# Expert FFN tile loop: reordered weight splitting, row turning and prefetch, with exact wait counts and a fourth b2 buffer

A Trainium2 kernel in raw Bass, reviewed for correctness before it was run.

## The reference

~~~python
import numpy as np
import jax
import jax.numpy as jnp
def _softmax(x, axis=-1):
    return jax.nn.softmax(x, axis=axis)
def _gelu(x):
    return jax.nn.gelu(x, approximate=True)
def _silu(x):
    return jax.nn.silu(x)
def _sigmoid(x):
    return jax.nn.sigmoid(x)
def _layernorm(x, axis=-1, eps=1e-05):
    m = jnp.mean(x, axis=axis, keepdims=True)
    v = jnp.var(x, axis=axis, keepdims=True)
    return (x - m) / jnp.sqrt(v + eps)
def _scatter_add(tgt, idx, src, axis=0):
    return tgt.at[idx].add(src)
def _segment_sum(src, seg, n):
    return jax.ops.segment_sum(src, seg, n)
kernel_name = 'mk_xattn_ffn_d1_seqx_r4_7b0150'
def setup_inputs(seed: int=0):
    np.random.seed(seed)
    _w = jnp.asarray
    def _rec_inputs():
        import jax
        import jax.numpy as jnp
        _rk = jax.random.key(seed)
        x = 7.22e-05 + 1 * jax.random.normal(jax.random.fold_in(_rk, 1), (8, 256, 256), jnp.float32)
        _lenS = 256 - jax.random.randint(jax.random.fold_in(_rk, 7), (8,), 0, max(1, 256 // 4) + 1, jnp.int32)
        _lenS2 = 256 - jax.random.randint(jax.random.fold_in(_rk, 8), (8,), 0, max(1, 256 // 4) + 1, jnp.int32)
        _ctx_1024P = jax.random.normal(jax.random.fold_in(_rk, 11), (8, 16, 256), jnp.float32)
        _ctx_1024c = jax.random.dirichlet(jax.random.fold_in(_rk, 511), 0.3 * jnp.ones((16,), jnp.float32), (8, 256))
        _ctx_1024t = jnp.einsum('bsk,bkd->bsd', _ctx_1024c, _ctx_1024P)
        _ctx_1024t = _ctx_1024t * jax.lax.rsqrt(jnp.mean(jnp.square(_ctx_1024t)) + 1e-12) * 0.953939
        ctx_1024 = 4.13588e-05 + 0.999923 * (_ctx_1024t + 0.3 * jax.random.normal(jax.random.fold_in(_rk, 611), (8, 256, 256), jnp.float32))
        _validS = jnp.arange(256)[None, :] < _lenS[:, None]
        _validS2 = jnp.arange(256)[None, :] < _lenS2[:, None]
        _causal = jnp.tril(jnp.ones((256, 256), dtype=bool))
        mask_BxS2_bf1 = jnp.ones((8, 256), dtype=bool)
        mask_BxSxS2_bf1 = jnp.ones((8, 256, 256), dtype=bool)
        return (x, ctx_1024, mask_BxS2_bf1, mask_BxSxS2_bf1)
    x, ctx_1024, mask_BxS2_bf1, mask_BxSxS2_bf1 = _rec_inputs()
    def _L0_xattn_setup():
        import jax, jax.numpy as jnp
        import numpy as np
        N, L, E, H = (4, 512, 256, 16)
        D = E // H
        key = jax.random.key(seed)
        ks = jax.random.split(key, 8)
        s = 1.0 / np.sqrt(E)
        return {'Q': jax.random.normal(ks[0], (N, L, E), jnp.float32), 'K': jax.random.normal(ks[1], (N, L, E), jnp.float32), 'V': jax.random.normal(ks[2], (N, L, E), jnp.float32), 'Wq': jax.random.normal(ks[3], (E, E), jnp.float32) * s, 'Wk': jax.random.normal(ks[4], (E, E), jnp.float32) * s, 'Wv': jax.random.normal(ks[5], (E, E), jnp.float32) * s, 'Wo': jax.random.normal(ks[6], (E, E), jnp.float32) * s, 'bo': jax.random.normal(ks[7], (E,), jnp.float32) * s, 'padding_mask': jnp.ones((N, L), dtype=bool), 'attention_mask': jnp.ones((N, L, L), dtype=bool)}
    _L0_xattn_all = _L0_xattn_setup()
    _L0_xattn_in = {k: v for k, v in _L0_xattn_all.items() if k in ('Wq', 'Wk', 'Wv', 'Wo', 'bo')}
    del _L0_xattn_all
    def _L0_ffn_setup():
        import jax, jax.numpy as jnp
        import numpy as np
        D_MODEL = 256
        N_EXPERTS = 8
        TOP_K = 2
        FFN_HIDDEN = 4 * D_MODEL
        key = jax.random.key(seed)
        ks = jax.random.split(key, 6)
        def xavier(k, shape):
            fan_in, fan_out = (shape[-2], shape[-1])
            lim = jnp.sqrt(6.0 / (fan_in + fan_out))
            return jax.random.uniform(k, shape, jnp.float32, -lim, lim)
        x = jax.random.normal(ks[0], (4, 512, D_MODEL), jnp.float32)
        w_gate = xavier(ks[1], (N_EXPERTS, D_MODEL))
        W1 = xavier(ks[2], (N_EXPERTS, D_MODEL, FFN_HIDDEN))
        b1 = jnp.zeros((N_EXPERTS, FFN_HIDDEN), jnp.float32)
        W2 = xavier(ks[3], (N_EXPERTS, FFN_HIDDEN, D_MODEL))
        b2 = jnp.zeros((N_EXPERTS, D_MODEL), jnp.float32)
        return {'x': x, 'w_gate': w_gate, 'W1': W1, 'b1': b1, 'W2': W2, 'b2': b2}
    _L0_ffn_all = _L0_ffn_setup()
    _L0_ffn_in = {k: v for k, v in _L0_ffn_all.items() if k in ('w_gate', 'W1', 'b1', 'W2', 'b2')}
    del _L0_ffn_all
    return {'x': x, 'ctx_1024': ctx_1024, 'mask_BxS2_bf1': mask_BxS2_bf1, 'mask_BxSxS2_bf1': mask_BxSxS2_bf1, 'L0_xattn_Wq': _L0_xattn_in['Wq'], 'L0_xattn_Wk': _L0_xattn_in['Wk'], 'L0_xattn_Wv': _L0_xattn_in['Wv'], 'L0_xattn_Wo': _L0_xattn_in['Wo'], 'L0_xattn_bo': _L0_xattn_in['bo'], 'L0_ffn_w_gate': _L0_ffn_in['w_gate'], 'L0_ffn_W1': _L0_ffn_in['W1'], 'L0_ffn_b1': _L0_ffn_in['b1'], 'L0_ffn_W2': _L0_ffn_in['W2'], 'L0_ffn_b2': _L0_ffn_in['b2']}
def reference(x, ctx_1024, mask_BxS2_bf1, mask_BxSxS2_bf1, L0_xattn_Wq, L0_xattn_Wk, L0_xattn_Wv, L0_xattn_Wo, L0_xattn_bo, L0_ffn_w_gate, L0_ffn_W1, L0_ffn_b1, L0_ffn_W2, L0_ffn_b2):
    import jax
    import jax.numpy as jnp
    def _L0_xattn_ref(Q, K, V, Wq, Wk, Wv, Wo, bo, padding_mask, attention_mask):
        import jax, jax.numpy as jnp
        import numpy as np
        N, L, E, H = (4, 512, 256, 16)
        D = E // H
        n, lq, e = Q.shape
        q = jnp.einsum('nle,fe->nlf', Q, Wq).reshape(n, lq, H, D).transpose(0, 2, 1, 3)
        k = jnp.einsum('nle,fe->nlf', K, Wk).reshape(n, -1, H, D).transpose(0, 2, 1, 3)
        v = jnp.einsum('nle,fe->nlf', V, Wv).reshape(n, -1, H, D).transpose(0, 2, 1, 3)
        attn = jnp.einsum('nhqd,nhkd->nhqk', q, k) / jnp.sqrt(jnp.asarray(D, q.dtype))
        neg_inf = jnp.asarray(-jnp.inf, attn.dtype)
        attn = jnp.where(padding_mask[:, None, :, None], attn, neg_inf)
        attn = jnp.where(attention_mask[:, None], attn, neg_inf)
        p = jax.nn.softmax(attn, axis=-1)
        out = jnp.einsum('nhqk,nhkd->nhqd', p, v)
        out = out.transpose(0, 2, 1, 3).reshape(n, lq, e)
        return jnp.einsum('nle,fe->nlf', out, Wo) + bo
    def _L0_ffn_ref(x, w_gate, W1, b1, W2, b2):
        import jax, jax.numpy as jnp
        import numpy as np
        D_MODEL = 256
        N_EXPERTS = 8
        TOP_K = 2
        FFN_HIDDEN = 4 * D_MODEL
        B, S, D = x.shape
        flat_x = x.reshape(-1, D)
        gate = jax.nn.softmax(flat_x @ w_gate.T, axis=-1)
        topk_scores, topk_idx = jax.lax.top_k(gate, TOP_K)
        cw = (jax.nn.one_hot(topk_idx, N_EXPERTS, dtype=flat_x.dtype) * topk_scores[..., None]).sum(axis=1)
        h = jax.nn.gelu(jnp.einsum('td,edh->teh', flat_x, W1) + b1, approximate=False)
        y = jnp.einsum('teh,ehd->ted', h, W2) + b2
        out = jnp.einsum('ted,te->td', y, cw)
        return out.reshape(B, S, D)
    x = x + _L0_xattn_ref(_layernorm(x, axis=-1), ctx_1024, ctx_1024, L0_xattn_Wq, L0_xattn_Wk, L0_xattn_Wv, L0_xattn_Wo, L0_xattn_bo, mask_BxS2_bf1, mask_BxSxS2_bf1)
    x = x + _L0_ffn_ref(_layernorm(x, axis=-1), L0_ffn_w_gate, L0_ffn_W1, L0_ffn_b1, L0_ffn_W2, L0_ffn_b2)
    return x
_drawn_inputs = setup_inputs
def setup_inputs(seed=0):
    import zlib
    import numpy as np
    out = dict(_drawn_inputs(seed))
    spreads = {'L0_ffn_b1': (0.0, 0.1), 'L0_ffn_b2': (0.0, 0.1)}
    factors = {}
    for name, (base, spread) in spreads.items():
        noise = np.random.default_rng([zlib.crc32(name.encode()), seed]).standard_normal(out[name].shape)
        drawn = base * np.exp(spread * noise) if base else spread * noise
        out[name] = jnp.asarray(drawn.astype(out[name].dtype))
    for name, factor in factors.items():
        out[name] = (out[name] * factor).astype(out[name].dtype)
    return out
~~~

## The kernel before

This version passed the check below.

Parts that the change does not touch are left out, as marked.

~~~python
from contextlib import ExitStack
import numpy as np
import concourse.bass as bass
from concourse import mybir
F32 = mybir.dt.float32
F32R = mybir.dt.float32r
BF16 = mybir.dt.bfloat16
U8 = mybir.dt.uint8
I32 = mybir.dt.int32
I16 = mybir.dt.int16
ALU = mybir.AluOpType
ACT = mybir.ActivationFunctionType
AX = mybir.AxisListType
P = 128
LN_EPS = 1e-5
BIG = 2.0 ** 100
FAR = 2.0 ** 17
class Step:
    def __init__(self, ctx, nc, name, by=1):
        self.sem, self.by, self.count, self.waited = ctx.enter_context(nc.semaphore(name)), by, 0, {}
    def did(self, instruction):
        instruction.then_inc(self.sem, self.by)
        self.count += self.by
def need(engine, step, count=None):
    count = step.count if count is None else count
    if count > step.waited.get(engine, 0):
        engine.wait_ge(step.sem, count)
# ... lines 28 to 57 left out
def build(nc, x, ctxT, pad, pad_c_in, mask, maskT, WqT_in, WkT_in, WvT_in, WoT_in, bo, wgT_in, W1, b1T_in, W2, b2, out):
    pe, dve, act, pool, sp = nc.tensor, nc.vector, nc.scalar, nc.gpsimd, nc.sync
    NB, L, E = x.shape
    NE, _, F = W1.shape
    D = 16
    H = E // D
    TT = L // P
    KC = E // P
    NT = NB * TT
    HALF = 4 * D
    MQ = H * HALF // P
    MF = F // P
    OQ = 4
    OS = P // OQ
    SCALE = 1.0 / float(np.sqrt(D))
    TS = 256
    TOP = 2
    REGION = NT * P + TS
    EXTRA = (TOP * NT * P - NE) // TS
    NTILE = NE + EXTRA
    MORE = NT * P // TS - 1
    assert TT == 2 and KC == 2 and H == 16 and MQ == 8
    x_d = x.rearrange("n (t p) e -> n p t e", p=P)
    c_d = ctxT.rearrange("n (k p) l -> n p k l", p=P)
# ... lines 82 to 84 left out
    lists = nc.dram_tensor("lists", [NE * REGION, E], F32, kind="Internal").ap()
    results = nc.dram_tensor("results", [NTILE * TS, E], F32, kind="Internal").ap()
    top = ExitStack()
    with top:
        def step(name, by=1):
            return Step(top, nc, name, by)
        def sb(ctx, name, shape, dt=F32):
            return ctx.enter_context(nc.sbuf_tensor(name, shape, dt))
        ident = sb(top, "ident", [P, P])
        x2 = sb(top, "x2", [P, NT, E])
        b1T = sb(top, "b1T", [P, NE * MF])
        less = sb(top, "less", [P, NE, NE])
        base = sb(top, "base", [P, NE])
# ... lines 98 to 103 left out
        w1_in = [sb(top, "w1_in0", [P, KC, F])]
        w2_in = [sb(top, "w2_in0", [P, MF, E])]
        A = ExitStack()
        bank = [A.enter_context(nc.psum_tensor(f"bank{i}", [P, 512], F32)) for i in range(8)]
        s1_bank, s2_bank, pv_bank = bank[0:2], bank[2:4], bank[4]
        MISC = (5, 6, 7)
# ... lines 110 to 135 left out
        Q = [sb(A, f"Q{i}", [P, MQ, L], F32R) for i in range(3)]
        K = [sb(A, f"K{i}", [P, MQ, L], F32R) for i in range(3)]
        V = [sb(A, f"V{i}", [P, TT, H, OS]) for i in range(3)]
# ... lines 139 to 170 left out
        ld_w.did(act.dma_start(b1T[:], b1T_in))
        ld_w.did(act.dma_start(bo_b[:], bo.rearrange("(o e) -> o e", o=1).to_broadcast([P, E])))
        ld_w.did(act.dma_start(pad_c[:], pad_c_in))
        ld_w.did(act.dma_start(pad_r[:].rearrange("p n l -> p (n l)"), pad.rearrange("(o n) l -> o (n l)", o=1)
                               .to_broadcast([P, NB * L])))
        made = {}
        def load(n):
# ... lines 178 to 223 left out
        need(dve, dve_c)
        dve_c.did(dve.tensor_scalar(sel[:], rows16[:].rearrange("p (h o) -> p h o", o=1).to_broadcast([P, H, P]),
                                    rowsm[:], None, ALU.mult))
        features = ident[:].rearrange("p (s o d) -> p s o d", o=1, d=D).to_broadcast([P, P // D, 2, D])
        for part in range(2):
            for other in range(2):
# ... lines 230 to 289 left out
        OT = [[sb(A, f"OT{i}{q}", [P, L]) for q in range(H // OQ)] for i in range(2)]
# ... lines 291 to 312 left out
        def turn_rows(source, src, tag, dst):
# ... lines 314 to 327 left out
            if len(dst) == 2:
                parts(v, dst[0][:], dst[1][:])
            else:
                act_misc.did(act.activation(dst[0][:], v, ACT.Copy))
            give(b)
# ... lines 333 to 345 left out
        def product(o, lhs, rhs):
# ... lines 347 to 349 left out
            return i
        def norm(n, which, src, dst, last_read):
            need(dve, pool_ln)
            for t in range(TT):
                dve_ln.did(dve.bn_stats(stats[which][:, t], src[:, t]))
            yield
            need(dve, dve_ln)
            for t in range(TT):
                dve_ln.did(dve.bn_aggr(mv[which][:, t], stats[which][:, t]))
            need(pool, dve_ln)
            pool_ln.did(pool.tensor_scalar(ve[which][:], mv[which][:, :, 1], LN_EPS, None, ALU.add))
            need(pool, pool_ln)
            pool_ln.did(pool.tensor_tensor(rstd[which][:], ve[which][:], half[:], ALU.pow))
            here = pool_ln.count
            yield
# ... lines 365 to 367 left out
            for t in range(TT):
                dve_ln.did(dve.tensor_scalar(dst[:, t], src[:, t], mv[which][:, t, 0:1], rstd[which][:, t:t + 1],
                                             ALU.subtract, ALU.mult))
            here = ((dve_ln, dve_ln.count),)
            yield
            made[("xn", "x2n")[which], n] = here
        def norm1(n):
            need(dve, ld_x[n % 2])
# ... lines 376 to 380 left out
        def masks(n):
            need(act, ld_m[n % 2])
            need(act, dve_misc, weights_done)
            need(act, pe_s1, max(n - 2, 0) * H)
            for t in range(TT):
                act_bq.did(act.activation(Bq[n % 3][:, t], min_[n % 2][:, 0, t], ACT.Identity, bias=nbig[:],
# ... lines 387 to 389 left out
            need(dve, ld_m[n % 2])
            need(dve, pe_s2, max(n - 2, 0) * H)
            dve_bk.did(dve.scalar_tensor_tensor(
                Bk[n % 3][:], min_[n % 2][:, 1], BIG, padR[:, n:n + 1].to_broadcast([P, TT, L]), ALU.mult, ALU.add))
            yield
            need(dve, act_bq, here)
            need(dve, dve_misc)
            dve_misc.did(dve.tensor_reduce(free_[:], Bq[n % 3][:], AX.X, ALU.max))
            need(dve, dve_misc)
            dve_misc.did(dve.tensor_scalar(free_[:], free_[:], 0.0, None, ALU.is_ge))
# ... lines 400 to 404 left out
            dve_misc.did(dve.tensor_tensor(nanb[:, n * TT:(n + 1) * TT], free_[:], free_[:], ALU.subtract))
        def project(n, which, w, src):
            tag = (("x", "c")[which], n)
            while tag not in made:
                yield
# ... lines 410 to 419 left out
            need(dve, pe_misc, here)
            parts(bank[b][:].rearrange("p (k l) -> p k l", k=KC), flat[which][0][:], flat[which][1][:])
            give(b)
            here = ((act_misc, act_misc.count), (dve_misc, dve_misc.count))
            yield
            made[("q", "k")[which], n] = here
        def heads_rows(n, which, pick, m0, dst):
            tag = (("q", "k")[which], n)
            while tag not in made:
                yield
            b = yield from claim()
            yield from wait_made(tag)
            for m in range(m0, m0 + 2):
                chunk, s = divmod(2 * m, P // D)
                for part in range(2):
                    i = pe.matmul(bank[b][:, (m - m0) * L:(m - m0 + 1) * L], pick[part][:, s:s + 2].rearrange(
                        "p s c d -> p (s c d)"), flat[which][part][:, chunk, :], start=(part == 0), stop=(part == 1))
            pe_misc.did(i)
            here = pe_misc.count
            yield
            need(act, pe_misc, here)
            need(act, pe_s2, max(n - 2, 0) * H)
            act_misc.did(act.activation(dst[n % 3][:, m0:m0 + 2].rearrange("p m l -> p (m l)"), bank[b][:], ACT.Copy))
            give(b)
            ready[n] = ((act_misc, act_misc.count), (act_bq, act_bq.count))
        def values(n):
# ... lines 446 to 455 left out
            need(act, pool_c)
            need(act, pe_pv, max(n - 2, 0) * H)
            act_misc.did(act.activation(V[n % 3][:, :, :, 0:D],
                                        bank[b][:].rearrange("p (t h d) -> p t h d", t=TT, d=D), ACT.Copy))
# ... lines 460 to 462 left out
        def max_rows(n):
            nm = nmax[n % 2][:].rearrange("p h (t o) -> p t o h", o=1).to_broadcast([P, TT, 2, H])
            hi, lo = mrep[:, :, :, 0, :], mrep[:, :, :, 1, :]
            need(dve, dve_max, (n + 1) * H)
# ... lines 467 to 480 left out
            need(act, pe_misc, here)
            need(act, pe_s2, max(n - 1, 0) * H)
            act_misc.did(act.activation(mT[n % 2][:], bank[b][:, 0:L], ACT.Copy))
            give(b)
# ... lines 485 to 488 left out
        def scores_for_max(g):
            n, h, r, m = head(g)
            b = s1_bank[g % 2]
            for stage, count in ready[n]:
                need(pe, stage, count)
            need(pe, dve_max, max(g - 1, 0))
            pe.matmul(b[:], identb[:], Bq[n % 3][:].rearrange("p t l -> p (t l)"), start=True, stop=False,
                      unmasked=None)
# ... lines 497 to 500 left out
        def take_max(g):
# ... lines 502 to 505 left out
            dve_max.did(dve.tensor_reduce(nmax[n % 2][:, h, :], s1_bank[g % 2][:].rearrange("p (t k) -> p t k", t=TT),
                                          AX.X, ALU.max, negate=True))
        def scores(g):
            n, h, r, m = head(g)
            b = s2_bank[g % 2]
            need(pe, act_exp, max(g - 1, 0))
            need(pe, act_misc, maxima[n])
            need(pe, dve_bk, n + 1)
# ... lines 514 to 522 left out
        def exponentials(g):
            need(act, pe_s2, g + 1)
            need(act, pe_pv, max(g - 2, 0))
            act_exp.did(act.activation(prob[g % 3][:].rearrange("p t l -> p (t l)"), s2_bank[g % 2][:], ACT.Exp,
                                       scale=SCALE))
# ... lines 528 to 545 left out
        def divide(n, t):
# ... lines 547 to 562 left out
            dve_misc.did(dve.tensor_tensor(ao[:, t].rearrange("p (h d) -> p h d", d=D), v[:, :, 0:D],
                                           rden[:].rearrange("p (h o) -> p h o", o=1).to_broadcast([P, H, D]),
                                           ALU.mult))
            give(b)
# ... lines 567 to 592 left out
        def route(n):
# ... lines 594 to 605 left out
            raw = bank[b][:, 0:TT * NE].rearrange("p (t e) -> p t e", e=NE)
            dve_misc.did(dve.tensor_reduce(mx[:], raw, AX.X, ALU.max))
            def over(v):
                return v.rearrange("p (t o) -> p t o", o=1).to_broadcast([P, TT, NE])
            need(dve, dve_misc)
            need(dve, dve_gate)
# ... lines 612 to 624 left out
            need(dve, dve_gate)
            dve_gate.did(dve.tensor_scalar(gate[:], lg[:], 0.0, None, ALU.max))
            need(dve, dve_gate)
            shape = [P, TT, NE, NE]
            gj = gate[:].rearrange("p t (o e) -> p t o e", o=1).to_broadcast(shape)
            gi = gate[:].rearrange("p t (e o) -> p t e o", o=1).to_broadcast(shape)
            dve_gate.did(dve.tensor_tensor(larger[:], gj, gi, ALU.is_gt))
            dve_gate.did(dve.tensor_tensor(equal[:], gj, gi, ALU.is_equal))
            need(dve, dve_gate)
            dve_gate.did(dve.tensor_tensor(equal[:], equal[:], less[:].rearrange("p (o e) j -> p o e j", o=1)
                                           .to_broadcast(shape), ALU.mult))
            need(dve, dve_gate)
            dve_gate.did(dve.tensor_tensor(larger[:], larger[:], equal[:], ALU.add))
# ... lines 638 to 640 left out
            T = slice(n * TT, (n + 1) * TT)
# ... lines 642 to 659 left out
            dve_misc.did(dve.tensor_tensor(place[:, T], bank[b][:, 0:TT * NE].rearrange("p (t e) -> p t e", e=NE),
                                           base[:].rearrange("p (o e) -> p o e", o=1).to_broadcast([P, TT, NE]),
                                           ALU.add))
            give(b)
# ... lines 664 to 673 left out
            need(dve, dve_gate)
            dve_gate.did(dve.tensor_reduce(ends[:, 1], off[:], AX.X, ALU.max))
            need(dve, dve_gate)
            need(dve, st_list[n % 2])
# ... lines 678 to 700 left out
            at(g0 - 1, lambda n=n: split_ctx(n))
            at(g0 + 1, lambda n=n: masks(n))
            at(g0 + 0, lambda n=n: project(n, 1, WkT, cT))
            for k, g in enumerate((2, 4, 5, 6)):
                at(g0 + g, lambda n=n, k=k: heads_rows(n, 1, pick_k, 2 * k, K))
            at(g0 + 3, lambda n=n: turn_rows(("xn", n), xn, ("x", n), xT))
            at(g0 + 5, lambda n=n: project(n, 0, WqT, xT))
            for k, g in enumerate((8, 9, 11, 12)):
                at(g0 + g, lambda n=n, k=k: heads_rows(n, 0, pick_q, 2 * k, Q))
            at(g0 + 13, lambda n=n: values(n))
            at((n + 1) * H, lambda n=n: max_rows(n))
            g1 = n * H + H - 1 + LAGV + 1
            at(g1 + 0, lambda n=n: divide(n, 0))
            at(g1 + 1, lambda n=n: divide(n, 1))
            at(g1 + 3, lambda n=n: turn_rows(("ao", n), ao, ("a", n), aT))
            at(g1 + 5, lambda n=n: output(n))
            at(g1 + 11, lambda n=n: turn_rows(("x2n", n), x2n[n % 2], ("y", n), [yT]))
            at(g1 + 13, lambda n=n: route(n))
        NG = NB * H
        going = []
        for g in range(min(starts), max(starts) + 2 * H):
            turns += given
            given.clear()
            if 0 <= g < NG:
                scores_for_max(g)
            if 0 <= g - LAG2 < NG:
                scores(g - LAG2)
            if 0 <= g - LAGV < NG:
                weighted(g - LAGV)
            if 0 <= g < NG:
                take_max(g)
            if 0 <= g - LAG2 < NG:
                exponentials(g - LAG2)
            if 0 <= g - LAGV < NG and (g - LAGV) % OQ == OQ - 1:
                copy_out(g - LAGV)
            going = [p for p in going if next(p, "end") != "end"]
            for piece in starts.get(g, []):
                p = piece()
                if next(p, "end") != "end":
                    going.append(p)
        assert not going
        with nc.tensor.If(hidden_keys):
            pe.write(masked=True)
        with nc.tensor.Else():
            pe.write(masked=False)
        pe = nc.tensor
        A.close()
        for engine in (sp, act, dve, pe, pool):
            for stage in (act_bq, dve_bk, dve_lo, pe_misc, dve_misc, act_misc, pe_pv, pe_s2, act_exp, dve_ln, dve_gate, dve_ot, pool_ln,
                          pool_x2):
                need(engine, stage)
        w1_in.append(sb(top, "w1_in1", [P, KC, F]))
        w2_in.append(sb(top, "w2_in1", [P, MF, E]))
        W1p = [[sb(top, f"W1p{i}{q}", [P, KC, F], F32R) for q in range(2)] for i in range(2)]
        W2p = [[sb(top, f"W2p{i}{q}", [P, MF, E], F32R) for q in range(2)] for i in range(2)]
        b2_in = [sb(top, f"b2_in{i}", [P, E]) for i in range(3)]
        b1c = [sb(top, f"b1c{i}", [P, MF]) for i in range(2)]
        xg = [sb(top, f"xg{i}", [P, TS // P, E]) for i in range(2)]
        xgT = [[sb(top, f"xgT{i}{q}", [P, KC, TS], F32R) for q in range(2)] for i in range(2)]
        hf = [sb(top, f"hf{i}", [P, 2, TS]) for i in range(2)]
        hp = [[sb(top, f"hp{i}{q}", [P, MF, TS], F32R) for q in range(2)] for i in range(2)]
        y = [sb(top, f"y{i}", [P, TS // P, E]) for i in range(2)]
        x_bank = [top.enter_context(nc.psum_tensor("x_bank", [P, 512], F32))]
        h_bank = [top.enter_context(nc.psum_tensor(f"h_bank{i}", [P, 2, TS], F32)) for i in range(4)]
        y_bank = [top.enter_context(nc.psum_tensor(f"y_bank{i}", [P, TS // P, E], F32)) for i in range(2)]
        n_bank = top.enter_context(nc.psum_tensor("n_bank", [P, NE], F32))
        count = sb(top, "count", [P, NE])
        steps = sb(top, "steps", [P, NE, MORE])
        extra = sb(top, "extra", [P, NE])
        prod = sb(top, "prod", [P, NE, NE])
        pre = sb(top, "pre", [P, NE])
        upto = sb(top, "upto", [P, NE])
        last = sb(top, "last", [P, 1])
        number = sb(top, "number", [P, EXTRA])
        over_ = sb(top, "over_", [P, EXTRA, NE])
        past = sb(top, "past", [P, EXTRA, NE])
        tile_e = sb(top, "tile_e", [P, EXTRA])
        tile_s = sb(top, "tile_s", [P, EXTRA])
        table = sb(top, "table", [P, 2, EXTRA], I32)
        zrow = sb(top, "zrow", [P, NE], I32)
        place_ = sb(top, "place_", [P, NT, NE])
        beyond = sb(top, "beyond", [P, NT, NE])
        shift = sb(top, "shift", [P, 2, NE])
        low = sb(top, "low", [P, NT])
        is_k = sb(top, "is_k", [P, 2, NT, NE])
        picked = sb(top, "picked", [P, NT, NE])
        found = sb(top, "found", [P, 2, NT])
        gates = sb(top, "gates", [P, 2, NT])
        index = sb(top, "index", [P, 2, NT], I32)
        dve_r, pool_r, pe_r = step("dve_r"), step("pool_r"), step("pe_r")
        ld_xg = [step(f"ld_xg{i}", 16) for i in range(2)]
        ld_b2 = [step(f"ld_b2{i}", 16) for i in range(3)]
        act_w, dve_w1, dve_w2 = step("act_w"), step("dve_w1"), step("dve_w2")
        pe_xg, act_xg, dve_xg = step("pe_xg"), step("act_xg"), step("dve_xg")
        pe_h, act_h, dve_h = step("pe_h"), step("act_h"), step("dve_h")
        pe_y, dve_y = step("pe_y"), step("dve_y")
        dve_b1, act_b1, act_hi = step("dve_b1"), step("act_b1"), step("act_hi")
        st_y = step("st_y", 16)
        ld_r = [step(f"ld_r{i}", 16) for i in range(4)]
        dve_o = step("dve_o")
        st_out = step("st_out", 16)
        for k in range(MORE):
            pool_r.did(pool.memset(steps[:, :, k:k + 1], float(TS * (k + 1))))
        for k in range(EXTRA):
            pool_r.did(pool.memset(number[:, k:k + 1], float(k)))
        def tables():
            def row(v, shape):
                return v.rearrange("p (o e) -> p o e", o=1).to_broadcast(shape)
            def col(v, shape):
                return v.rearrange("p (e o) -> p e o", o=1).to_broadcast(shape)
            pe_r.did(pe.matmul(n_bank[:], onesb[:], run[:], start=True, stop=True))
            need(dve, pe_r)
            need(dve, pool_r)
            dve_r.did(dve.tensor_copy(count[:], n_bank[:]))
            yield
            need(dve, dve_r)
            dve_r.did(dve.tensor_tensor(zrow[:], count[:], base[:], ALU.add))
            yield
            need(dve, dve_r)
            dve_r.did(dve.tensor_tensor(steps[:], col(count[:], [P, NE, MORE]), steps[:], ALU.is_gt))
            yield
            need(dve, dve_r)
            dve_r.did(dve.tensor_reduce(extra[:], steps[:], AX.X, ALU.add))
            yield
            need(dve, dve_r)
            dve_r.did(dve.tensor_tensor(prod[:], row(extra[:], [P, NE, NE]), less[:], ALU.mult))
            yield
            need(dve, dve_r)
            dve_r.did(dve.tensor_reduce(pre[:], prod[:], AX.X, ALU.add))
            yield
            need(dve, dve_r)
            dve_r.did(dve.tensor_tensor(upto[:], pre[:], extra[:], ALU.add))
            yield
            need(dve, dve_r)
            dve_r.did(dve.tensor_scalar(last[:], upto[:, NE - 1:NE], -1.0, None, ALU.add))
            yield
            need(dve, dve_r)
            dve_r.did(dve.tensor_scalar(number[:], number[:], last[:], None, ALU.min))
            yield
            need(dve, dve_r)
            full = [P, EXTRA, NE]
            dve_r.did(dve.tensor_tensor(over_[:], row(upto[:], full), col(number[:], full), ALU.is_le))
            yield
            need(dve, dve_r)
            dve_r.did(dve.tensor_reduce(tile_e[:], over_[:], AX.X, ALU.add))
            yield
            need(dve, dve_r)
# ... lines 848 to 865 left out
            table_done.append(dve_r.count)
            bt = base[:].rearrange("p (o e) -> p o e", o=1).to_broadcast([P, NT, NE])
            dve_r.did(dve.tensor_tensor(place_[:], place[:], bt, ALU.subtract))
            yield
# ... lines 870 to 878 left out
            need(dve, dve_r)
            dve_r.did(dve.tensor_scalar(beyond[:], place_[:], float(TS), None, ALU.is_ge))
            yield
            need(dve, dve_r)
            wide = [P, NT, NE]
            dve_r.did(dve.tensor_tensor(beyond[:], beyond[:], row(shift[:, 1], wide), ALU.mult))
            yield
            need(dve, dve_r)
            dve_r.did(dve.tensor_tensor(place_[:], place_[:], row(shift[:, 0], wide), ALU.add))
            yield
            need(dve, dve_r)
            dve_r.did(dve.tensor_tensor(place_[:], place_[:], beyond[:], ALU.add))
            yield
            need(dve, dve_r)
            dve_r.did(dve.scalar_tensor_tensor(beyond[:], chosen[:], -FAR, place[:], ALU.mult, ALU.add))
            yield
            need(dve, dve_r)
            dve_r.did(dve.tensor_reduce(low[:], beyond[:], AX.X, ALU.min))
            yield
            need(dve, dve_r)
            dve_r.did(dve.tensor_tensor(is_k[:, 0], beyond[:], col(low[:], wide), ALU.is_equal))
            yield
            need(dve, dve_r)
            dve_r.did(dve.tensor_tensor(is_k[:, 1], chosen[:], is_k[:, 0], ALU.subtract))
            yield
            need(dve, dve_r)
            for k in range(TOP):
                dve_r.did(dve.tensor_tensor(picked[:], is_k[:, k], place_[:], ALU.mult))
                yield
                need(dve, dve_r)
                dve_r.did(dve.tensor_reduce(found[:, k], picked[:], AX.X, ALU.add))
                yield
                need(dve, dve_r)
                dve_r.did(dve.tensor_copy(index[:, k], found[:, k]))
                yield
                need(dve, dve_r)
                dve_r.did(dve.tensor_tensor(picked[:], is_k[:, k], weight[:], ALU.mult))
                yield
                need(dve, dve_r)
                dve_r.did(dve.tensor_reduce(gates[:, k], picked[:], AX.X, ALU.add))
                yield
                need(dve, dve_r)
        W1_d = W1.rearrange("e (k p) f -> e p k f", p=P)
        W2_d = W2.rearrange("e (m p) d -> e p m d", p=P)
        b2_d = b2.rearrange("(o e) d -> o e d", o=1)
        where = {}
        def load_weights(i):
            k = i % 2
            if i < NE:
                w1, w2, bb = W1_d[i], W2_d[i], b2_d[:, i, :]
            else:
                e = where[i][1]
                w1, w2 = (w[bass.ds(e, 1)].rearrange("o p a b -> (o p) a b") for w in (W1_d, W2_d))
                bb = b2_d[:, bass.ds(e, 1), :].rearrange("o u d -> o (u d)")
            if i > 1:
                need(sp, dve_w1)
            ld_w1[k].did(sp.dma_start(w1_in[k][:], w1))
            if i > 1:
                need(sp, dve_w2)
            ld_w2[k].did(sp.dma_start(w2_in[k][:], w2))
            need(sp, dve_y)
            ld_b2[i % 3].did(sp.dma_start(b2_in[i % 3][:], bb.to_broadcast([P, E])))
        def load_rows(i):
            k = i % 2
            if i >= NE:
                need(sp, dve_r, table_done[0])
                where[i] = (sp.value_load(table[0:1, 0, i - NE:i - NE + 1], min_val=0, max_val=NE * REGION - TS),
                            sp.value_load(table[0:1, 1, i - NE:i - NE + 1], min_val=0, max_val=NE - 1))
            if i == 0:
                need(sp, st_list[0])
                need(sp, st_list[1])
                need(sp, st_zero)
                ld_b2[0].did(sp.dma_start(b2_in[0][:], b2_d[:, 0, :].to_broadcast([P, E])))
            if i == NE:
                need(sp, ld_xg[0])
                need(sp, ld_xg[1])
                for e in range(NE):
                    z = sp.value_load(zrow[0:1, e:e + 1], min_val=e * REGION, max_val=e * REGION + REGION - TS)
                    st_zero.did(sp.dma_start(lists[bass.ds(z, TS), :].rearrange("(t p) e -> p t e", p=P), zero[:]))
                need(sp, st_zero)
            rows_ = lists[i * REGION:i * REGION + TS, :] if i < NE else lists[bass.ds(where[i][0], TS), :]
            need(sp, pe_xg)
            ld_xg[k].did(sp.dma_start(xg[k][:], rows_.rearrange("(t p) e -> p t e", p=P)))
        def split(i, which, part):
            src, dst, ld, stage, reader = ((w1_in, W1p, ld_w1, dve_w1, pe_h), (w2_in, W2p, ld_w2, dve_w2, pe_y))[which]
            k = i % 2
            n = src[k].shape[1] // 2
            c = slice(part * n, (part + 1) * n)
            need(act, ld[k])
            need(act, reader)
            act_w.did(act.activation(dst[k][0][:, c], src[k][:, c], ACT.Copy))
            yield
            need(dve, ld[k])
            need(dve, reader)
            need(dve, act_w)
            stage.did(dve.tensor_tensor(dst[k][1][:, c], src[k][:, c], dst[k][0][:, c].bitcast(F32), ALU.subtract))
        def turn_tile(i):
            k = i % 2
            need(pe, ld_xg[k])
            need(pe, dve_xg)
            for kc in range(KC):
                for t in range(TS // P):
                    ins = pe.transpose(x_bank[0][:, kc * TS + t * P:kc * TS + (t + 1) * P],
                                       xg[k][:, t, kc * P:(kc + 1) * P], ident[:])
            pe_xg.did(ins)
            need(act, pe_xg)
            need(act, pe_h)
            v = x_bank[0][:].rearrange("p (k l) -> p k l", k=KC)
            act_xg.did(act.activation(xgT[k][0][:], v, ACT.Copy))
            need(dve, act_xg)
            dve_xg.did(dve.tensor_tensor(xgT[k][1][:], v, xgT[k][0][:].bitcast(F32), ALU.subtract))
        def bias1(i):
            if i < NE:
                return b1T[:, i * MF:(i + 1) * MF]
            e = dve.value_load(table[0:1, 1, i - NE:i - NE + 1], min_val=0, max_val=NE - 1)
            need(dve, act_h)
            need(dve, act_b1)
            dve_b1.did(dve.tensor_copy(b1c[i % 2][:], b1T[:, bass.ds(e * MF, MF)]))
            return b1c[i % 2][:]
        def hidden(i, pair):
            k = i % 2
            b = h_bank[pair]
            need(pe, act_h, max(act_h.count - 6, 0))
            if pair == 0:
                need(pe, dve_w1)
                need(pe, dve_xg)
            for u in range(2):
                m = 2 * pair + u
                terms = [(kc, a, c) for kc in range(KC) for a, c in ((0, 0), (0, 1), (1, 0))]
                for j, (kc, a, c) in enumerate(terms):
                    ins = pe.matmul(b[:, u, :], W1p[k][a][:, kc, m * P:(m + 1) * P], xgT[k][c][:, kc, :],
                                    start=(j == 0), stop=(j == len(terms) - 1))
            pe_h.did(ins)
        def gelu(i, pair, bias):
            need(act, pe_h, i * (MF // 2) + pair + 1)
            need(act, dve_h, max(dve_h.count - 1, 0))
            need(act, act_hi, max(act_hi.count - 1, 0))
            need(act, dve_b1)
            for u in range(2):
                m = 2 * pair + u
                act_h.did(act.activation(hf[pair % 2][:, u], h_bank[pair][:, u], ACT.Gelu, bias=bias[:, m:m + 1]))
        def hidden_parts(i, pair):
            k = i % 2
            c = slice(2 * pair, 2 * pair + 2)
            need(act, act_h)
            need(act, pe_y)
            act_hi.did(act.activation(hp[k][0][:, c], hf[pair % 2][:], ACT.Copy))
            need(dve, act_hi)
            dve_h.did(dve.tensor_tensor(hp[k][1][:, c], hf[pair % 2][:], hp[k][0][:, c].bitcast(F32), ALU.subtract))
        def outputs(i, t):
            k = i % 2
            need(pe, dve_h, h_done[i])
            need(pe, dve_w2, 2 * (i + 1))
            need(pe, dve_y)
            terms = [(m, a, c) for m in range(MF) for a, c in ((0, 0), (0, 1), (1, 0))]
            for j, (m, a, c) in enumerate(terms):
                ins = pe.matmul(y_bank[k][:, t, :], hp[k][a][:, m, t * P:(t + 1) * P], W2p[k][c][:, m, :],
                                start=(j == 0), stop=(j == len(terms) - 1))
            if t == TS // P - 1:
                pe_y.did(ins)
        def store(i):
            k = i % 2
            need(dve, pe_y, i + 1)
            need(dve, ld_b2[i % 3])
            need(dve, st_y)
            for t in range(TS // P):
                dve_y.did(dve.tensor_tensor(y[k][:, t], y_bank[k][:, t], b2_in[i % 3][:], ALU.add))
            need(act, dve_y)
            st_y.did(act.dma_start(results[i * TS:(i + 1) * TS, :].rearrange("(t p) e -> p t e", p=P), y[k][:]))
        h_done = {}
        table_done = []
        load_weights(1)
        load_rows(0)
        load_rows(1)
        for j, which in ((0, 0), (0, 1), (1, 0)):
            for part in range(2):
                for _ in split(j, which, part):
                    pass
        need(act, pe_misc)
        act_b1.did(act.activation(b1c[0][:, 0:1], b1T[:, 0:1], ACT.Gelu))
        turn_tile(0)
        working = tables()
        for i in range(NTILE + 1):
            if i < NTILE:
                bias = bias1(i)
                for pair in range(MF // 2):
                    hidden(i, pair)
                    gelu(i, pair, bias)
                    which, j = (1, i) if pair < 2 else (0, i + 1)
                    s = split(j, which, pair % 2) if 0 < i and j < NTILE else iter(())
                    hidden_parts(i, pair)
                    next(s, None)
                    next(s, None)
                    for _ in range(2):
                        next(working, None)
                h_done[i] = dve_h.count
            if i + 1 < NTILE:
                turn_tile(i + 1)
            if i:
                for t in range(TS // P):
                    outputs(i - 1, t)
                store(i - 1)
            if i + 2 < NTILE:
                load_rows(i + 2)
                load_weights(i + 2)
        got = [[sb(top, f"got{k}{j}", [P, E]) for j in range(4)] for k in range(TOP)]
        need(pool, st_y)
        need(pool, dve_r)
        def gather(T):
            need(pool, dve_o)
            for k in range(TOP):
                ld_r[T % 4].did(pool.indirect_dma_start(
                    out=got[k][T % 4][:], out_offset=None, in_=results,
                    in_offset=bass.IndirectOffsetOnAxis(ap=index[:, k, T:T + 1], axis=0)))
        for T in range(3):
            gather(T)
        for T in range(NT):
            if T + 3 < NT:
                gather(T + 3)
            need(dve, ld_r[T % 4])
            for k in range(TOP):
                need(dve, dve_o)
                dve_o.did(dve.scalar_tensor_tensor(x2[:, T], got[k][T % 4][:], gates[:, k, T:T + 1], x2[:, T],
                                                   ALU.mult, ALU.add))
            if T % 4 == 3:
                need(sp, dve_o)
                st_out.did(sp.dma_start(out_d[:, T - 3:T + 1], x2[:, T - 3:T + 1]))
        need(sp, st_out)
def kernel(x, ctx_1024, mask_BxS2_bf1, mask_BxSxS2_bf1, L0_xattn_Wq, L0_xattn_Wk, L0_xattn_Wv, L0_xattn_Wo,
           L0_xattn_bo, L0_ffn_w_gate, L0_ffn_W1, L0_ffn_b1, L0_ffn_W2, L0_ffn_b2):
    import concourse.bacc as bacc
    from concourse.bass_utils import run_bass_kernel_spmd
    tokens, p = mask_BxS2_bf1.size, P
    named = dict(x=x, ctxT=ctx_1024.transpose(0, 2, 1), pad=mask_BxS2_bf1,
                 pad_c_in=mask_BxS2_bf1.reshape(tokens // p, p).T, mask=mask_BxSxS2_bf1,
                 maskT=mask_BxSxS2_bf1.transpose(0, 2, 1), WqT_in=L0_xattn_Wq.T, WkT_in=L0_xattn_Wk.T,
                 WvT_in=L0_xattn_Wv.T, WoT_in=L0_xattn_Wo.T, bo=L0_xattn_bo, wgT_in=L0_ffn_w_gate.T, W1=L0_ffn_W1,
                 b1T_in=L0_ffn_b1.reshape(-1, p).T, W2=L0_ffn_W2, b2=L0_ffn_b2)
    nc = bacc.Bacc("TRN2", target_bir_lowering=False, num_devices=1)
    arrays, args = {}, {}
    for name, a in named.items():
        a = np.ascontiguousarray(a)
        if a.dtype == bool:
            a = a.view(np.uint8)
        arrays[f"in_{name}"] = a
        args[name] = nc.dram_tensor(f"in_{name}", a.shape, mybir.dt.from_np(a.dtype), kind="ExternalInput").ap()
    out = nc.dram_tensor("out_0", np.shape(x), F32, kind="ExternalOutput").ap()
    build(nc, out=out, **args)
    r = run_bass_kernel_spmd(nc, [arrays], core_ids=[0])
    return r.results[0]["out_0"]
~~~

## The change

The change moves work inside each expert tile so that loads and the W1 splits of the next tile start earlier. W1 of the next tile is split during the first two hidden pairs and W2 of the current tile during the last two. The next tile's rows are transposed after pair 1, and the row and weight loads for tile i+2 are issued after pairs 2 and 3 instead of after the output matmuls. Waits that took the latest count now name the exact count for the buffer's last reader, and b2 gets a fourth slot because its load now precedes `store(i-1)`.

~~~diff
--- before.py
+++ after.py
@@ -752,9 +752,9 @@
         w1_in.append(sb(top, "w1_in1", [P, KC, F]))
         w2_in.append(sb(top, "w2_in1", [P, MF, E]))
         W1p = [[sb(top, f"W1p{i}{q}", [P, KC, F], F32R) for q in range(2)] for i in range(2)]
         W2p = [[sb(top, f"W2p{i}{q}", [P, MF, E], F32R) for q in range(2)] for i in range(2)]
-        b2_in = [sb(top, f"b2_in{i}", [P, E]) for i in range(3)]
+        b2_in = [sb(top, f"b2_in{i}", [P, E]) for i in range(4)]
         b1c = [sb(top, f"b1c{i}", [P, MF]) for i in range(2)]
         xg = [sb(top, f"xg{i}", [P, TS // P, E]) for i in range(2)]
         xgT = [[sb(top, f"xgT{i}{q}", [P, KC, TS], F32R) for q in range(2)] for i in range(2)]
         hf = [sb(top, f"hf{i}", [P, 2, TS]) for i in range(2)]
@@ -788,9 +788,9 @@
         gates = sb(top, "gates", [P, 2, NT])
         index = sb(top, "index", [P, 2, NT], I32)
         dve_r, pool_r, pe_r = step("dve_r"), step("pool_r"), step("pe_r")
         ld_xg = [step(f"ld_xg{i}", 16) for i in range(2)]
-        ld_b2 = [step(f"ld_b2{i}", 16) for i in range(3)]
+        ld_b2 = [step(f"ld_b2{i}", 16) for i in range(4)]
         act_w, dve_w1, dve_w2 = step("act_w"), step("dve_w1"), step("dve_w2")
         pe_xg, act_xg, dve_xg = step("pe_xg"), step("act_xg"), step("dve_xg")
         pe_h, act_h, dve_h = step("pe_h"), step("act_h"), step("dve_h")
         pe_y, dve_y = step("pe_y"), step("dve_y")
@@ -930,15 +930,15 @@
                 e = where[i][1]
                 w1, w2 = (w[bass.ds(e, 1)].rearrange("o p a b -> (o p) a b") for w in (W1_d, W2_d))
                 bb = b2_d[:, bass.ds(e, 1), :].rearrange("o u d -> o (u d)")
             if i > 1:
-                need(sp, dve_w1)
+                need(sp, dve_w1, 2 * (i - 1))
             ld_w1[k].did(sp.dma_start(w1_in[k][:], w1))
             if i > 1:
-                need(sp, dve_w2)
+                need(sp, dve_w2, 2 * (i - 1))
             ld_w2[k].did(sp.dma_start(w2_in[k][:], w2))
             need(sp, dve_y)
-            ld_b2[i % 3].did(sp.dma_start(b2_in[i % 3][:], bb.to_broadcast([P, E])))
+            ld_b2[i % 4].did(sp.dma_start(b2_in[i % 4][:], bb.to_broadcast([P, E])))
         def load_rows(i):
             k = i % 2
             if i >= NE:
                 need(sp, dve_r, table_done[0])
@@ -963,14 +963,15 @@
             src, dst, ld, stage, reader = ((w1_in, W1p, ld_w1, dve_w1, pe_h), (w2_in, W2p, ld_w2, dve_w2, pe_y))[which]
             k = i % 2
             n = src[k].shape[1] // 2
             c = slice(part * n, (part + 1) * n)
+            read_ = (MF // 2, 1)[which] * max(i - 1, 0)
             need(act, ld[k])
-            need(act, reader)
+            need(act, reader, read_)
             act_w.did(act.activation(dst[k][0][:, c], src[k][:, c], ACT.Copy))
             yield
             need(dve, ld[k])
-            need(dve, reader)
+            need(dve, reader, read_)
             need(dve, act_w)
             stage.did(dve.tensor_tensor(dst[k][1][:, c], src[k][:, c], dst[k][0][:, c].bitcast(F32), ALU.subtract))
         def turn_tile(i):
             k = i % 2
@@ -1038,12 +1039,12 @@
                 pe_y.did(ins)
         def store(i):
             k = i % 2
             need(dve, pe_y, i + 1)
-            need(dve, ld_b2[i % 3])
+            need(dve, ld_b2[i % 4])
             need(dve, st_y)
             for t in range(TS // P):
-                dve_y.did(dve.tensor_tensor(y[k][:, t], y_bank[k][:, t], b2_in[i % 3][:], ALU.add))
+                dve_y.did(dve.tensor_tensor(y[k][:, t], y_bank[k][:, t], b2_in[i % 4][:], ALU.add))
             need(act, dve_y)
             st_y.did(act.dma_start(results[i * TS:(i + 1) * TS, :].rearrange("(t p) e -> p t e", p=P), y[k][:]))
         h_done = {}
         table_done = []
@@ -1063,25 +1064,26 @@
                 bias = bias1(i)
                 for pair in range(MF // 2):
                     hidden(i, pair)
                     gelu(i, pair, bias)
-                    which, j = (1, i) if pair < 2 else (0, i + 1)
+                    which, j = (0, i + 1) if pair < 2 else (1, i)
                     s = split(j, which, pair % 2) if 0 < i and j < NTILE else iter(())
                     hidden_parts(i, pair)
                     next(s, None)
                     next(s, None)
                     for _ in range(2):
                         next(working, None)
+                    if pair == 1 and i + 1 < NTILE:
+                        turn_tile(i + 1)
+                    if pair == 2 and i + 2 < NTILE:
+                        load_rows(i + 2)
+                    if pair == 3 and i + 2 < NTILE:
+                        load_weights(i + 2)
                 h_done[i] = dve_h.count
-            if i + 1 < NTILE:
-                turn_tile(i + 1)
             if i:
                 for t in range(TS // P):
                     outputs(i - 1, t)
                 store(i - 1)
-            if i + 2 < NTILE:
-                load_rows(i + 2)
-                load_weights(i + 2)
         got = [[sb(top, f"got{k}{j}", [P, E]) for j in range(4)] for k in range(TOP)]
         need(pool, st_y)
         need(pool, dve_r)
         def gather(T):
~~~

## The check

The check is the build for the chip, then a run in the instruction-level simulator with its race detector on. The run must end, and the outputs must be finite and agree with the reference within bounds. The ways it can end:

A. it passes
B. a data race: two accesses to the same memory (SBUF, PSUM or DRAM) that nothing orders, a PSUM bank conflict among them
C. a semaphore race: a wait that different increments can meet, or an increment or clear that is not ordered with a wait and can change what the wait sees
D. deadlock or hang: instructions wait on each other for ever, whether the build finds the cycle, the simulator stops, or the run times out
E. NaN or inf turns up in an output or on the way
F. wrong values: finite, but they differ from the reference by more than the check allows
G. a read of memory that was never written or still holds another tile's data, or an access out of bounds
H. the build refuses the kernel: no space, an operand or instruction that the hardware rules do not allow, or a check of the builder such as low-precision accumulation
I. the chip stops the program with an error

## The review, before the run

Sizes: NT=16, NE=8, EXTRA=15, NTILE=23, MF=8, so there are four pairs per tile.

**W1p/W2p overwritten by `split`.** `read_ = (MF // 2, 1)[which] * max(i - 1, 0)`.
- W1p[j%2] was last read by `hidden(j-2)`. `pe_h` counts 4 per tile, so 4(j-1) covers tiles 0..j-2.
- W2p[j%2] was last read by `outputs(j-2)`. `pe_y` counts 1 per tile, so j-1 is exact.
- The earlier DVE read of the high part is ordered through PE, because `hidden` and `outputs` waited on `dve_w1` and `dve_w2`.
- The prologue splits W1(0), W2(0) and W1(1). Trip 1 then does W1(2) and W2(1), so no split is skipped or repeated. At i=22, j=23 is refused by `j < NTILE`.

**w1_in/w2_in overwritten by loads.** `need(sp, dve_w1, 2 * (i - 1))` for load q means splits 0..q-2 are done, and slot q%2 was last read by split q-2.
- For W2, split(q-2) is traced at pairs 2 and 3 of trip q-2. `load_weights(q)` is traced after it at pair 3, so the count 2(q-1) already exists.
- At q=2 the prologue supplies the 2 for each.
- ACT's reads are covered by `need(dve, act_w)` before the DVE increment.
- The latest-count wait `need(act, ld[k])` still names the right load. W2(i) is split before load i+2 is traced, and W1(i+1) before load i+3.

**b2_in.** At trip i, `need(sp, dve_y)` covers stores 0..i-2. Slot (i+2)%4 last held b2 of i-2, so it is free. Three slots would have collided with the pending `store(i-1)`. All uses of b2_in and ld_b2 changed to `% 4`. Each semaphore has only one load outstanding.

**Turning rows early.**
- `turn_tile(i+1)` after pair 1 waits on `ld_xg[(i+1)%2]`, issued in trip i-1 at pair 2 (prologue for tile 1).
- x_bank reuse waits on `dve_xg`, and that DVE read follows ACT's.
- xgT[(i+1)%2] was last read by `hidden(i-1)`. `need(act, pe_h)` covers it, and DVE follows through `act_xg`.
- `hidden(i,2)` and `hidden(i,3)` read the other xgT slot. `hidden(i+1,0)` waits for the newest `dve_xg`.

**Row loads.** `load_rows(i+2)` at pair 2 waits on `pe_xg`, which includes turns 0..i+1. xg[i%2] was read by turn i.
- At trip 6 `load_rows(8)` needs `table_done[0]`. By then `working` has advanced 54 times, and the table is finished after roughly 11 visible yields plus those in 18 hidden lines.
- `where[i]` is set at pair 2, before `load_weights` uses it at pair 3.
- The zeroing still waits for all eight first loads.

**h_bank, hf, hp, y_bank.** `act_h.count - 6` still equals 8i+2·pair-6, the end of `gelu(i-1, pair)`. hp waits on `pe_y` after `outputs(i-2)`. The order of outputs and store is unchanged. PSUM remains 1+4+2+1 = 8 banks.

**Deadlock.** SP at trip i waits for turn(i+1), split W1(i) (previous trip), split W2(i) (this trip's pair 3) and store(i-2). None of these needs a load SP has yet to issue. W1(i+1) at pair 0 depends on a load issued at pair 3 of the previous trip, after W2(i-1) was split there. PE, ACT and DVE only wait on earlier points of the trace.

**Space.** b2 adds 1 KiB per partition. Visible second-phase tensors, `got` included, come to about 182 KiB. The Trainium skill's "SBUF — State Buffer" page gives about 208 KiB usable.

**Numerics.** The operations and the order of each sum are unchanged.

**Least trust.** The extra b2 slot shifts everything allocated after it by 1 KiB over freed phase-A memory. The pool memsets of `steps` and `number` run before SP waits on `st_list`. If a scatter source or index still in flight lay exactly there, a race would appear. Phase A's layout is not fully visible, but a 1 KiB shift newly landing on such a buffer is unlikely.

A 92%, B 3%, C 1%, D 1.5%, E 0.3%, F 1%, G 0.5%, H 0.5%, I 0.2%.
Forecast: A.

## The result

The version passed the check.

## An earlier try

An earlier version of this change gave wrong values:

~~~text
output 0 (8, 256, 256): relative error 6.321e-02 (under 2e-2 is asked for); farthest at (0, 5, 252): 0.7950311899185181 for 0.25146615505218506
~~~

From that version to this one:

~~~diff
--- before.py
+++ after.py
@@ -747,19 +747,19 @@
         A.close()
         for engine in (sp, act, dve, pe, pool):
             for stage in (act_bq, dve_bk, dve_lo, pe_misc, dve_misc, act_misc, pe_pv, pe_s2, act_exp, dve_ln, dve_gate, dve_ot, pool_ln,
                           pool_x2):
                 need(engine, stage)
         w1_in.append(sb(top, "w1_in1", [P, KC, F]))
         w2_in.append(sb(top, "w2_in1", [P, MF, E]))
         W1p = [[sb(top, f"W1p{i}{q}", [P, KC, F], F32R) for q in range(2)] for i in range(2)]
         W2p = [[sb(top, f"W2p{i}{q}", [P, MF, E], F32R) for q in range(2)] for i in range(2)]
-        b2_in = [sb(top, f"b2_in{i}", [P, E]) for i in range(3)]
+        b2_in = [sb(top, f"b2_in{i}", [P, E]) for i in range(4)]
         b1c = [sb(top, f"b1c{i}", [P, MF]) for i in range(2)]
         xg = [sb(top, f"xg{i}", [P, TS // P, E]) for i in range(2)]
         xgT = [[sb(top, f"xgT{i}{q}", [P, KC, TS], F32R) for q in range(2)] for i in range(2)]
         hf = [sb(top, f"hf{i}", [P, 2, TS]) for i in range(2)]
         hp = [[sb(top, f"hp{i}{q}", [P, MF, TS], F32R) for q in range(2)] for i in range(2)]
         y = [sb(top, f"y{i}", [P, TS // P, E]) for i in range(2)]
         x_bank = [top.enter_context(nc.psum_tensor("x_bank", [P, 512], F32))]
         h_bank = [top.enter_context(nc.psum_tensor(f"h_bank{i}", [P, 2, TS], F32)) for i in range(4)]
         y_bank = [top.enter_context(nc.psum_tensor(f"y_bank{i}", [P, TS // P, E], F32)) for i in range(2)]
@@ -783,19 +783,19 @@
         shift = sb(top, "shift", [P, 2, NE])
         low = sb(top, "low", [P, NT])
         is_k = sb(top, "is_k", [P, 2, NT, NE])
         picked = sb(top, "picked", [P, NT, NE])
         found = sb(top, "found", [P, 2, NT])
         gates = sb(top, "gates", [P, 2, NT])
         index = sb(top, "index", [P, 2, NT], I32)
         dve_r, pool_r, pe_r = step("dve_r"), step("pool_r"), step("pe_r")
         ld_xg = [step(f"ld_xg{i}", 16) for i in range(2)]
-        ld_b2 = [step(f"ld_b2{i}", 16) for i in range(3)]
+        ld_b2 = [step(f"ld_b2{i}", 16) for i in range(4)]
         act_w, dve_w1, dve_w2 = step("act_w"), step("dve_w1"), step("dve_w2")
         pe_xg, act_xg, dve_xg = step("pe_xg"), step("act_xg"), step("dve_xg")
         pe_h, act_h, dve_h = step("pe_h"), step("act_h"), step("dve_h")
         pe_y, dve_y = step("pe_y"), step("dve_y")
         dve_b1, act_b1, act_hi = step("dve_b1"), step("act_b1"), step("act_hi")
         st_y = step("st_y", 16)
         ld_r = [step(f"ld_r{i}", 16) for i in range(4)]
         dve_o = step("dve_o")
         st_out = step("st_out", 16)
@@ -931,19 +931,19 @@
                 w1, w2 = (w[bass.ds(e, 1)].rearrange("o p a b -> (o p) a b") for w in (W1_d, W2_d))
                 bb = b2_d[:, bass.ds(e, 1), :].rearrange("o u d -> o (u d)")
             if i > 1:
                 need(sp, dve_w1, 2 * (i - 1))
             ld_w1[k].did(sp.dma_start(w1_in[k][:], w1))
             if i > 1:
                 need(sp, dve_w2, 2 * (i - 1))
             ld_w2[k].did(sp.dma_start(w2_in[k][:], w2))
             need(sp, dve_y)
-            ld_b2[i % 3].did(sp.dma_start(b2_in[i % 3][:], bb.to_broadcast([P, E])))
+            ld_b2[i % 4].did(sp.dma_start(b2_in[i % 4][:], bb.to_broadcast([P, E])))
         def load_rows(i):
             k = i % 2
             if i >= NE:
                 need(sp, dve_r, table_done[0])
                 where[i] = (sp.value_load(table[0:1, 0, i - NE:i - NE + 1], min_val=0, max_val=NE * REGION - TS),
                             sp.value_load(table[0:1, 1, i - NE:i - NE + 1], min_val=0, max_val=NE - 1))
             if i == 0:
                 need(sp, st_list[0])
                 need(sp, st_list[1])
@@ -958,24 +958,25 @@
                 need(sp, st_zero)
             rows_ = lists[i * REGION:i * REGION + TS, :] if i < NE else lists[bass.ds(where[i][0], TS), :]
             need(sp, pe_xg)
             ld_xg[k].did(sp.dma_start(xg[k][:], rows_.rearrange("(t p) e -> p t e", p=P)))
         def split(i, which, part):
             src, dst, ld, stage, reader = ((w1_in, W1p, ld_w1, dve_w1, pe_h), (w2_in, W2p, ld_w2, dve_w2, pe_y))[which]
             k = i % 2
             n = src[k].shape[1] // 2
             c = slice(part * n, (part + 1) * n)
+            read_ = (MF // 2, 1)[which] * max(i - 1, 0)
             need(act, ld[k])
-            need(act, reader)
+            need(act, reader, read_)
             act_w.did(act.activation(dst[k][0][:, c], src[k][:, c], ACT.Copy))
             yield
             need(dve, ld[k])
-            need(dve, reader)
+            need(dve, reader, read_)
             need(dve, act_w)
             stage.did(dve.tensor_tensor(dst[k][1][:, c], src[k][:, c], dst[k][0][:, c].bitcast(F32), ALU.subtract))
         def turn_tile(i):
             k = i % 2
             need(pe, ld_xg[k])
             need(pe, dve_xg)
             for kc in range(KC):
                 for t in range(TS // P):
                     ins = pe.transpose(x_bank[0][:, kc * TS + t * P:kc * TS + (t + 1) * P],
@@ -1033,22 +1034,22 @@
             terms = [(m, a, c) for m in range(MF) for a, c in ((0, 0), (0, 1), (1, 0))]
             for j, (m, a, c) in enumerate(terms):
                 ins = pe.matmul(y_bank[k][:, t, :], hp[k][a][:, m, t * P:(t + 1) * P], W2p[k][c][:, m, :],
                                 start=(j == 0), stop=(j == len(terms) - 1))
             if t == TS // P - 1:
                 pe_y.did(ins)
         def store(i):
             k = i % 2
             need(dve, pe_y, i + 1)
-            need(dve, ld_b2[i % 3])
+            need(dve, ld_b2[i % 4])
             need(dve, st_y)
             for t in range(TS // P):
-                dve_y.did(dve.tensor_tensor(y[k][:, t], y_bank[k][:, t], b2_in[i % 3][:], ALU.add))
+                dve_y.did(dve.tensor_tensor(y[k][:, t], y_bank[k][:, t], b2_in[i % 4][:], ALU.add))
             need(act, dve_y)
             st_y.did(act.dma_start(results[i * TS:(i + 1) * TS, :].rearrange("(t p) e -> p t e", p=P), y[k][:]))
         h_done = {}
         table_done = []
         load_weights(1)
         load_rows(0)
         load_rows(1)
         for j, which in ((0, 0), (0, 1), (1, 0)):
             for part in range(2):
~~~

## Which parts matter

Each of these was run through the same check:

- the change without its part at lines 756 to 756 (from `b2_in = [sb(top, f"b2_in{i}", [P, E]) for i in range(3)]`) of the kernel before: was refused by the build ("IndexError: list index out of range /   line 1128, in kernel: build(nc, out=out, **args) /   line 1080, in build: load_weights(i + 2)")
- the change without its part at lines 792 to 940 (from `ld_b2 = [step(f"ld_b2{i}", 16) for i in range(3)]`) of the kernel before: was refused by the build ("IndexError: list index out of range /   line 1128, in kernel: build(nc, out=out, **args) /   line 1085, in build: store(i - 1)")

## Why

The riskiest part is the rotation of `b2_in`, and the earlier try decides it.

**b2 rotation.** At trip i, `load_weights(i + 2)` now runs at pair 3, while `store(i - 1)` still comes at the end of the trip. `need(sp, dve_y)` takes the count so far. That is two per store, so 2(i-1), which covers stores 0 to i-2. With four slots, load i+2 goes to slot (i+2)%4 = (i-2)%4, whose last reader is `store(i-2)`. The fit is exact. In the kernel before, the load came after `store(i-1)`, so three slots fitted exactly there too.

The earlier try had the new order with three slots. At trip 1, load 3 goes to `b2_in[0]` before `store(0)` is traced. `store(0)` then executes `need(dve, ld_b2[i % 3])` with the latest count, 32 (loads 0 and 3). So it waits for the overwrite and adds tile 3's bias to tile 0's rows. The read is ordered after the wrong write, which accounts for finite wrong values (6.321e-02). By the same count, tiles 0 to 19 got the bias of the tile three further on. Tiles 20 to 22 did not, because trips 21 to 23, in which they are stored, issue no load.

The fixing diff also gave `split` its `read_` counts. Those weaken a wait or leave it equal, so they cannot be what mended the values, though no run separates the two.

The two runs with a part left out show that the sizes and indices belong together. With three `b2_in` tiles, `load_weights(3)` indexes slot 3. With three `ld_b2`, and `load_weights` back at `% 3` because the same part holds it, `store(3)` does. Both ended in "IndexError: list index out of range".

**W1p and W2p.** `read_ = (MF // 2, 1)[which] * max(i - 1, 0)` gives 4(i-1) or i-1. That is all of `hidden` or `outputs` up to tile i-2, the last reader of slot i%2. In the loop ACT has already waited for as much by then: `gelu` of the same pair waits on a higher `pe_h` count, and `hidden_parts` of the same trip waits on `pe_y`. DVE follows through `need(dve, act_w)`, so by reading these counts add no ordering of their own here.

**w1_in and w2_in.** `need(sp, dve_w1, 2 * (i - 1))` and its W2 twin cover splits 0 to i-2, and slot i%2 was last read by split i-2. `need(dve, act_w)` carries ACT's read into the DVE increment.

The place of the call matters. W2(i) is split at pairs 2 and 3, and the load follows the second half. If `load_weights` stood at pair 2, it would come before the second half in code order. SP would wait for that half's `dve_w2`, and ACT, at the later half, would wait through `need(act, ld[k])` for the load SP had not issued. That is a cycle (not run).

**Rows and table.** `turn_tile(i + 1)` at pair 1 waits for a load issued at pair 2 of trip i-1 (tile 1's is in the prologue). `load_rows(i + 2)` at pair 2 waits on `pe_xg`, which includes turns 0 to i+1, while `xg[i%2]` was read by turn i. `xgT[(i+1)%2]` was last read by `hidden(i-1)`, which `need(act, pe_h)` covers. `load_rows(8)` is called after 54 steps of `working`. Had `table_done` still been empty, `table_done[0]` would have stopped the build.

**Not settled.** No run restores the old latest-count waits on their own. By reading, the old waits are stricter or equal, so the exact counts should affect overlap only. Nothing shown measures time.

## On a chip

No chip run is shown, so whether the new order is faster there is open. The Trainium skill's page on ScalarE activation tables describes Gelu as a table fit with its own error bound; that the simulator gives the chip's exact Gelu values is not shown.

## The review in hindsight

The review was right, and the deciding step was the b2 count: "`need(sp, dve_y)` covers stores 0..i-2. Slot (i+2)%4 last held b2 of i-2, so it is free." Its next sentence, "Three slots would have collided with the pending `store(i-1)`", is what the earlier try shows. It did not go on to say that the latest-count wait in `store` would have turned that collision into ordered, finite wrong values.

The exact counts in `split` and `load_weights` were worked out against the last reader of each slot, and the 54 steps of `working` before `load_rows(8)` are counted correctly.

The choice of what to trust least pointed to the 1 KiB shift over phase-A memory, which the passing run did not flag, while the rotation depth, which the review had counted correctly, was the place where a version of this change had failed.

## What to carry to other kernels

When a load is moved ahead of a consumer in the same trip, recount the rotation depth: name the last store its wait covers, and check that the slot's last reader is that store or an earlier one. A wait for the latest count of a slot's load semaphore can hide a rotation that is too short, because the reader waits for the overwrite and takes the wrong data in good order. When the depth changes, change the tiles, the semaphores and every index together; the two runs with a part left out stopped in the build.
